# Macaron block (FFN, recurrent cell, FFN) in hand-synchronised engine streams: completion semaphores for the key and query broadcast loads, split by 16-step group

A Trainium2 kernel in raw Bass, reviewed for correctness before it was run.

## The reference

~~~python
import numpy as np
import jax
import jax.numpy as jnp
def _softmax(x, axis=-1):
    return jax.nn.softmax(x, axis=axis)
def _gelu(x):
    return jax.nn.gelu(x, approximate=True)
def _silu(x):
    return jax.nn.silu(x)
def _sigmoid(x):
    return jax.nn.sigmoid(x)
def _layernorm(x, axis=-1, eps=1e-05):
    m = jnp.mean(x, axis=axis, keepdims=True)
    v = jnp.var(x, axis=axis, keepdims=True)
    return (x - m) / jnp.sqrt(v + eps)
def _scatter_add(tgt, idx, src, axis=0):
    return tgt.at[idx].add(src)
def _segment_sum(src, seg, n):
    return jax.ops.segment_sum(src, seg, n)
kernel_name = 'mk_macaron_d1_jaxref_r8_3f96a9'
def setup_inputs(seed: int=0):
    np.random.seed(seed)
    _w = jnp.asarray
    def _L0_attn_setup():
        import jax, jax.numpy as jnp
        import numpy as np
        B, T, D = (8, 256, 128)
        H, N = (8, 32)
        def _xavier(key, shape, fan_in, fan_out):
            lim = float(np.sqrt(6.0 / (fan_in + fan_out)))
            return jax.random.uniform(key, shape, jnp.float32, -lim, lim)
        def _reference_tuple_inner(x, W_in, W_k, W_v, W_q, W_beta, b_beta, W_out):
            b, t, d = x.shape
            h, n = b_beta.shape
            xp = jax.nn.silu(jnp.einsum('btd,ed->bte', x, W_in))
            def proj(W):
                return jnp.einsum('btd,md->btm', xp, W).reshape(b, t, h, n).transpose(1, 0, 2, 3)
            k_all = proj(W_k)
            v_all = proj(W_v)
            q_all = proj(W_q)
            beta_all = jax.nn.sigmoid(proj(W_beta) + b_beta)
            S0 = jnp.zeros((b, h, n, n), x.dtype)
            def step(S, inp):
                k, v, q, beta = inp
                kn = k / (jnp.linalg.norm(k, axis=-1, keepdims=True) + 1e-06)
                retrieved = jnp.einsum('bhij,bhj->bhi', S, kn)
                delta = v - retrieved
                S = jnp.tanh(beta[..., None] * S + delta[..., None] * kn[..., None, :])
                Sq = jnp.einsum('bhij,bhj->bhi', S, q)
                out = Sq * jax.nn.silu(Sq)
                return (S, out)
            S_final, outs = jax.lax.scan(step, S0, (k_all, v_all, q_all, beta_all))
            cell_out = outs.transpose(1, 0, 2, 3).reshape(b, t, h * n)
            y = jnp.einsum('btm,dm->btd', cell_out, W_out)
            return (y, S_final)
        key = jax.random.key(seed)
        ks = jax.random.split(key, 8)
        x = jax.random.normal(ks[0], (B, T, D), jnp.float32)
        W_in = _xavier(ks[1], (D, D), D, D)
        W_k = _xavier(ks[2], (H * N, D), N, D)
        W_v = _xavier(ks[3], (H * N, D), N, D)
        W_q = _xavier(ks[4], (H * N, D), N, D)
        W_beta = _xavier(ks[5], (H * N, D), N, D)
        b_beta = jnp.full((H, N), 2.0, jnp.float32)
        W_out = _xavier(ks[6], (D, H * N), H * N, D)
        return {'x': x, 'W_in': W_in, 'W_k': W_k, 'W_v': W_v, 'W_q': W_q, 'W_beta': W_beta, 'b_beta': b_beta, 'W_out': W_out}
    _L0_attn_in = _L0_attn_setup()
    def _L0_ffn_setup():
        import jax, jax.numpy as jnp
        import numpy as np
        TOP_K = 8
        key = jax.random.key(seed)
        ks = jax.random.split(key, 6)
        B, S, D, F, E = (2, 128, 128, 64, 64)
        x = jax.random.normal(ks[0], (B, S, D), dtype=jnp.float32)
        centroids = jax.random.normal(ks[1], (E, D), dtype=jnp.float32) * 0.05
        expert_biases = jnp.zeros((E,), dtype=jnp.float32)
        Ws_up = jax.random.normal(ks[2], (D, F), dtype=jnp.float32) / np.sqrt(D)
        Ws_down = jax.random.normal(ks[3], (F, D), dtype=jnp.float32) / np.sqrt(F)
        W_up = jax.random.normal(ks[4], (E, D, F), dtype=jnp.float32) / np.sqrt(D)
        W_down = jax.random.normal(ks[5], (E, F, D), dtype=jnp.float32) / np.sqrt(F)
        return {'x': x, 'centroids': centroids, 'expert_biases': expert_biases, 'Ws_up': Ws_up, 'Ws_down': Ws_down, 'W_up': W_up, 'W_down': W_down}
    _L0_ffn_in = _L0_ffn_setup()
    _d = {'L0_attn_x': _L0_attn_in['x'], 'L0_attn_W_in': _L0_attn_in['W_in'], 'L0_attn_W_k': _L0_attn_in['W_k'], 'L0_attn_W_v': _L0_attn_in['W_v'], 'L0_attn_W_q': _L0_attn_in['W_q'], 'L0_attn_W_beta': _L0_attn_in['W_beta'], 'L0_attn_b_beta': _L0_attn_in['b_beta'], 'L0_attn_W_out': _L0_attn_in['W_out'], 'L0_ffn_centroids': _L0_ffn_in['centroids'], 'L0_ffn_expert_biases': _L0_ffn_in['expert_biases'], 'L0_ffn_Ws_up': _L0_ffn_in['Ws_up'], 'L0_ffn_Ws_down': _L0_ffn_in['Ws_down'], 'L0_ffn_W_up': _L0_ffn_in['W_up'], 'L0_ffn_W_down': _L0_ffn_in['W_down']}
    _x0 = _d['L0_attn_x']
    _d['L0_attn_x'] = jax.random.normal(jax.random.fold_in(jax.random.key(seed), 1), (2, 1024, 128), dtype=_x0.dtype)
    del _x0
    return _d
def reference(L0_attn_x, L0_attn_W_in, L0_attn_W_k, L0_attn_W_v, L0_attn_W_q, L0_attn_W_beta, L0_attn_b_beta, L0_attn_W_out, L0_ffn_centroids, L0_ffn_expert_biases, L0_ffn_Ws_up, L0_ffn_Ws_down, L0_ffn_W_up, L0_ffn_W_down):
    def _L0_attn_ref(x, W_in, W_k, W_v, W_q, W_beta, b_beta, W_out):
        import jax, jax.numpy as jnp
        import numpy as np
        B, T, D = (8, 256, 128)
        H, N = (8, 32)
        def _xavier(key, shape, fan_in, fan_out):
            lim = float(np.sqrt(6.0 / (fan_in + fan_out)))
            return jax.random.uniform(key, shape, jnp.float32, -lim, lim)
        def _reference_tuple_inner(x, W_in, W_k, W_v, W_q, W_beta, b_beta, W_out):
            b, t, d = x.shape
            h, n = b_beta.shape
            xp = jax.nn.silu(jnp.einsum('btd,ed->bte', x, W_in))
            def proj(W):
                return jnp.einsum('btd,md->btm', xp, W).reshape(b, t, h, n).transpose(1, 0, 2, 3)
            k_all = proj(W_k)
            v_all = proj(W_v)
            q_all = proj(W_q)
            beta_all = jax.nn.sigmoid(proj(W_beta) + b_beta)
            S0 = jnp.zeros((b, h, n, n), x.dtype)
            def step(S, inp):
                k, v, q, beta = inp
                kn = k / (jnp.linalg.norm(k, axis=-1, keepdims=True) + 1e-06)
                retrieved = jnp.einsum('bhij,bhj->bhi', S, kn)
                delta = v - retrieved
                S = jnp.tanh(beta[..., None] * S + delta[..., None] * kn[..., None, :])
                Sq = jnp.einsum('bhij,bhj->bhi', S, q)
                out = Sq * jax.nn.silu(Sq)
                return (S, out)
            S_final, outs = jax.lax.scan(step, S0, (k_all, v_all, q_all, beta_all))
            cell_out = outs.transpose(1, 0, 2, 3).reshape(b, t, h * n)
            y = jnp.einsum('btm,dm->btd', cell_out, W_out)
            return (y, S_final)
        return _reference_tuple_inner(x, W_in, W_k, W_v, W_q, W_beta, b_beta, W_out)[0]
    def _L0_ffn_ref(x, centroids, expert_biases, Ws_up, Ws_down, W_up, W_down):
        import jax, jax.numpy as jnp
        import numpy as np
        TOP_K = 8
        B, S, D = x.shape
        E = centroids.shape[0]
        T = B * S
        xf = x.reshape(T, D)
        shared = jax.nn.silu(xf @ Ws_up) @ Ws_down
        aff = xf @ centroids.T
        biased = aff + expert_biases
        _, idx = jax.lax.top_k(biased, TOP_K)
        sel = jnp.take_along_axis(aff, idx, axis=1)
        w = jax.nn.sigmoid(sel)
        w = w / (jnp.sum(w, axis=-1, keepdims=True) + 1e-08)
        cw = jnp.zeros((T, E), dtype=x.dtype).at[jnp.arange(T)[:, None], idx].add(w)
        h = jax.nn.silu(jnp.einsum('td,edf->etf', xf, W_up))
        y = jnp.einsum('etf,efd->etd', h, W_down)
        routed = jnp.einsum('etd,te->td', y, cw)
        return (shared + routed).reshape(B, S, D)
    x = L0_attn_x
    x = x + 0.5 * _L0_ffn_ref(_layernorm(x, axis=-1), L0_ffn_centroids, L0_ffn_expert_biases, L0_ffn_Ws_up, L0_ffn_Ws_down, L0_ffn_W_up, L0_ffn_W_down)
    x = x + _L0_attn_ref(_layernorm(x, axis=-1), L0_attn_W_in, L0_attn_W_k, L0_attn_W_v, L0_attn_W_q, L0_attn_W_beta, L0_attn_b_beta, L0_attn_W_out)
    x = x + 0.5 * _L0_ffn_ref(_layernorm(x, axis=-1), L0_ffn_centroids, L0_ffn_expert_biases, L0_ffn_Ws_up, L0_ffn_Ws_down, L0_ffn_W_up, L0_ffn_W_down)
    return x
_drawn_inputs = setup_inputs
def setup_inputs(seed=0):
    import zlib
    import numpy as np
    out = dict(_drawn_inputs(seed))
    spreads = {'L0_attn_b_beta': (2.0, 0.2), 'L0_ffn_expert_biases': (0.0, 0.1)}
    factors = {}
    for name, (base, spread) in spreads.items():
        noise = np.random.default_rng([zlib.crc32(name.encode()), seed]).standard_normal(out[name].shape)
        drawn = base * np.exp(spread * noise) if base else spread * noise
        out[name] = jnp.asarray(drawn.astype(out[name].dtype))
    for name, factor in factors.items():
        out[name] = (out[name] * factor).astype(out[name].dtype)
    return out
~~~

## The kernel before

This version failed with a semaphore race:

~~~text
SemaphoreRace: DVE (I-6175) waits for semaphore $125 kb_in >= 64, which can be met by SP (I-83) (incremented it to 16), SP (I-85) (incremented it to 32), SP (I-87) (incremented it to 48), SP (I-89) (incremented it to 64) and also by SP (I-95) (incremented it to 112), SP (I-97) (incremented it to 128), SP (I-99) (incremented it to 144), SP (I-101) (incremented it to 160): on hardware the wait may pass after either.
~~~

~~~python
from contextlib import ExitStack
import concourse.bass as bass
from concourse import mybir
F32 = mybir.dt.float32
ALU = mybir.AluOpType
ACT = mybir.ActivationFunctionType
AX = mybir.AxisListType
P = 128
D = 128
HEADS, N = 8, 32
M = HEADS * N
E, F = 64, 64
EC = E * F // P
B, T = 2, 1024
STEPS = 64
TILES = T // STEPS
G = 4
GRP = 16
NGRP = STEPS // GRP
RING = 32
HALF = STEPS // 2
W1 = N + 1
LN_EPS, NORM_EPS, SUM_EPS = 1e-5, 1e-6, 1e-8
CH = EC + 1
GD, GT, GA = 13, 3, 3
PD, PP, PT, PA = 9, 2, 3, 7
BCAST = 0
def macaron_program(nc, x, w_in, w_k, w_v, w_q, w_beta, b_beta, w_out, cent, ebias, ws_up, ws_down, w_up, w_down,
                    out, key_rows, query_rows):
    with ExitStack() as ctx:
        def sb(name, shape):
            return ctx.enter_context(nc.sbuf_tensor(name, shape, F32))
        def ps(name):
            return ctx.enter_context(nc.psum_tensor(name, [P, 512], F32))
        def sem(name):
            return ctx.enter_context(nc.semaphore(name))
        WU = sb("WU", [P, EC, 2, F])
        WD = sb("WD", [P, EC, D])
        WSU = sb("WSU", [P, F])
        WSD = sb("WSD", [F, D])
        CENT = sb("CENT", [P, E])
        EB = sb("EB", [P, E])
        WIN = sb("WIN", [P, D])
        WK = sb("WK", [P, M])
        WQ = sb("WQ", [P, M])
        WV = sb("WV", [P, M])
        WB = sb("WB", [P, M])
        WO = sb("WO", [P, 2, D])
        BB = sb("BB", [P, 2])
        IDENT = sb("IDENT", [P, P])
        SEL = sb("SEL", [E, E, F])
        POW = sb("POW", [P, 16])
        XA = sb("XA", [P, D])
        X1N = sb("X1N", [P, D])
        X1P = sb("X1P", [P, D])
        X2 = sb("X2", [P, D])
        OT = sb("OT", [P, D])
        XT = sb("XT", [P, 2, P])
        CT = sb("CT", [E, 2, P])
        HS = sb("HS", [P, 2, 2, P])
        HG = sb("HG", [P, 2, 2, P])
        HSH = sb("HSH", [F, 2, P])
        st = [sb(f"st{u}", [P, 6]) for u in range(3)]
        mv = [sb(f"mv{u}", [P, 2]) for u in range(3)]
        ve = [sb(f"ve{u}", [P, 1]) for u in range(3)]
        rstd = [sb(f"rstd{u}", [P, 1]) for u in range(3)]
        xn = [sb(f"xn{u}", [P, D]) for u in range(3)]
        biased = [sb(f"biased{u}", [P, E]) for u in range(2)]
        top8 = [sb(f"top8{u}", [P, 8]) for u in range(2)]
        rest = [sb(f"rest{u}", [P, E]) for u in range(2)]
        chosen = [sb(f"chosen{u}", [P, E]) for u in range(2)]
        th_aff = [sb(f"th_aff{u}", [P, E]) for u in range(2)]
        w2 = [sb(f"w2{u}", [P, E]) for u in range(2)]
        wsum = [sb(f"wsum{u}", [P, 3]) for u in range(2)]
        cw = [sb(f"cw{u}", [P, P]) for u in range(2)]
        XNT = sb("XNT", [P, P])
        XP = sb("XP", [P, P])
        KSQ = sb("KSQ", [P, M])
        KSS = sb("KSS", [P, 4, HEADS])
        KT = sb("KT", [P, HEADS, W1])
        QT = sb("QT", [P, M])
        VN = sb("VN", [P, 2, B, STEPS])
        BN = sb("BN", [P, 2, B, STEPS])
        BT = sb("BT", [P, 2, B, STEPS])
        KB = sb("KB", [P, STEPS, G, W1])
        QB = sb("QB", [P, STEPS, G, N])
        SR = sb("SR", [P, RING, G, W1])
        PR = sb("PR", [P, G, W1])
        DEL = sb("DEL", [P, G])
        WT = sb("WT", [P, G, N])
        QS = sb("QS", [P, G, N])
        UU = sb("UU", [P, G, N])
        PQ = sb("PQ", [P, STEPS, G, N])
        SQS = sb("SQS", [P, STEPS, G])
        CO = sb("CO", [P, 2, B, STEPS])
        up_ps = [ps("up0"), ps("up1")]
        acc = [ps("acc0"), ps("acc1")]
        cell_ps = ps("cell_ps")
        kq_ps = ps("kq_ps")
        vb_ps = ps("vb_ps")
        gate_ps = [ps("gate_ps"), vb_ps]
        weights_in = sem("weights_in")
        pool_consts, dve_consts = sem("pool_consts"), sem("dve_consts")
        x_in = sem("x_in")
        gd = [sem("gd0"), sem("gd1")]
        gp = [sem("gp0"), sem("gp1")]
        gt = [sem("gt0"), sem("gt1")]
        ga = [sem("ga0"), sem("ga1")]
        up_done, silu_done, gated, down_done = sem("up_done"), sem("silu_done"), sem("gated"), sem("down_done")
        x1_done, out_ready, out_stored = sem("x1_done"), sem("out_ready"), sem("out_stored")
        pd, pp, pt, pa = sem("pd"), sem("pp"), sem("pt"), sem("pa")
        k_stored, q_stored, kb_in, qb_in, v_placed, beta_placed = (sem(s) for s in (
            "k_stored", "q_stored", "kb_in", "qb_in", "v_placed", "beta_placed"))
        prod_done, delta_done, outer_done, u_done, s_done, bs_done, pq_done = (sem(s) for s in (
            "prod_done", "delta_done", "outer_done", "u_done", "s_done", "bs_done", "pq_done"))
        sq_done, osilu_done, co_done, y_done, x2_done = (sem(s) for s in (
            "sq_done", "osilu_done", "co_done", "y_done", "x2_done"))
        carried = sem("carried")
        def each_iteration(eng, body):
            body(0, (True, False, False))
            body(1, (True, True, False))
            with eng.Fori(2, TILES - 1) as k:
                body(k, (True, True, True))
            body(TILES - 1, (True, True, True))
            body(TILES, (False, True, True))
            body(TILES + 1, (False, False, True))
        def g_of(h):
            return slice(2 * h, 2 * h + 2)
        NW = 15
        block = ctx.enter_context(nc.Block())
        @block.sync
        def _(sp):
            sp.dma_start(XA[0:STEPS, :], x[0, 0:STEPS, :]).then_inc(x_in, 16)
            sp.dma_start(XA[STEPS:P, :], x[1, 0:STEPS, :]).then_inc(x_in, 16)
            for dst, src in ((CENT[:], cent), (EB[:], ebias.partition_broadcast(P)), (WSU[:], ws_up), (WSD[:], ws_down),
                             (WU[:], w_up.rearrange("(c m) d f -> d c m f", m=2)),
                             (WD[:], w_down.rearrange("(c m) f d -> (m f) c d", m=2)),
                             (WIN[:], w_in), (WK[:], w_k), (WQ[:], w_q), (WV[:], w_v), (WB[:], w_beta),
                             (WO[:], w_out.rearrange("(h p) d -> p h d", h=2)),
                             (BB[:], b_beta)):
                sp.dma_start(dst, src).then_inc(weights_in, 16)
            def iteration(k, has):
                if has[0]:
                    for b in range(B):
                        if b == 0:
                            sp.wait_ge(pd, k * PD + 8)
                        dst = key_rows.rearrange("s t (b h) w -> b t h s w", b=B)[b]
                        for h in range(2):
                            sp.dma_start(dst[:, h], KT[b * STEPS:(b + 1) * STEPS, 4 * h:4 * h + 4, :]).then_inc(k_stored, 16)
                    for b in range(B):
                        if b == 0:
                            sp.wait_ge(pa, k * PA + 4)
                        dst = query_rows.rearrange("s t (b h) w -> b t h s w", b=B)[b]
                        for h in range(2):
                            sp.dma_start(dst[:, h], QT[b * STEPS:(b + 1) * STEPS, 128 * h:128 * h + 128].rearrange(
                                "t (s w) -> t s w", s=4)).then_inc(q_stored, 16)
                    sp.wait_ge(x1_done, 2 * k + 2)
                    sp.sem_inc(carried, 1)
                    if not isinstance(k, int) or k + 1 < TILES:
                        for b in range(B):
                            sp.dma_start(XA[b * STEPS:(b + 1) * STEPS, :],
                                         x[b, bass.ds((k + 1) * STEPS, STEPS), :]).then_inc(x_in, 16)
                if has[2]:
                    sp.wait_ge(out_ready, k - 1)
                    sp.sem_inc(carried, 1)
                    for b in range(B):
                        sp.dma_start(out[b, bass.ds((k - 2) * STEPS, STEPS), :],
                                     OT[b * STEPS:(b + 1) * STEPS, :]).then_inc(out_stored, 16)
                if has[0]:
                    sp.wait_ge(k_stored, 64 * (k + 1))
                    sp.wait_ge(q_stored, 64 * (k + 1))
                    for r in range(NGRP):
                        if has[1]:
                            sp.wait_ge(pq_done, (k - 1) * STEPS + GRP * (r + 1))
                        for s in range(4):
                            rows = slice(N * s, N * s + N)
                            steps = slice(GRP * r, GRP * r + GRP)
                            sp.dma_start(KB[rows, steps, :, :].rearrange("p t g w -> p (t g w)"),
                                         key_rows[s, steps].rearrange("t g w -> (t g w)").partition_broadcast(N)).then_inc(kb_in, 16)
                            sp.dma_start(QB[rows, steps, :, :].rearrange("p t g w -> p (t g w)"),
                                         query_rows[s, steps].rearrange("t g w -> (t g w)").partition_broadcast(N)).then_inc(qb_in, 16)
                    sp.wait_ge(kb_in, 64 * NGRP * (k + 1))
                    sp.wait_ge(qb_in, 64 * NGRP * (k + 1))
                    sp.sem_inc(carried, 1)
            each_iteration(sp, iteration)
            sp.wait_ge(out_stored, 32 * TILES)
        @block.gpsimd
        def _(pool):
            pool.memset(IDENT[:], 0.0).then_inc(pool_consts, 1)
            pool.memset(POW[:, 0:8], -0.5)
            pool.memset(POW[:, 8:16], 0.5).then_inc(pool_consts, 1)
            pool.wait_ge(pool_consts, 2)
            pool.affine_select(out=IDENT[:], in_=IDENT[:], compare_op=ALU.not_equal, fill=1.0, base=0,
                               pattern=[[-1, P]], channel_multiplier=1).then_inc(pool_consts, 1)
            pool.wait_ge(pool_consts, 3)
            pool.tensor_copy(SEL[:], IDENT[0:E, 0:E].unsqueeze(2).to_broadcast([E, E, F])).then_inc(pool_consts, 1)
            def iteration(k, has):
                for u, j in ((1, k - 2), (0, k)):
                    if has[2 if u else 0]:
                        pool.wait_ge(gd[u], j * GD + 3)
                        pool.tensor_tensor(rstd[u][:], ve[u][:], POW[:, 0:1], ALU.pow).then_inc(gp[u], 1)
                if has[0]:
                    pool.wait_ge(pd, k * PD + 3)
                    pool.tensor_tensor(rstd[2][:], ve[2][:], POW[:, 0:1], ALU.pow).then_inc(pp, 1)
                    pool.wait_ge(pd, k * PD + 5)
                    pool.tensor_tensor(KSS[:, 1, :], KSS[:, 0, :], POW[:, 8:16], ALU.pow).then_inc(pp, 1)
            each_iteration(pool, iteration)
        @block.tensor
        def _(pe):
            pe.wait_ge(weights_in, 16 * 13)
            pe.wait_ge(pool_consts, 4)
            pe.wait_ge(dve_consts, 2)
            def gate_step(u, j, n):
                if n == 1:
                    pe.wait_ge(gd[u], j * GD + 4)
                    pe.transpose(gate_ps[u][:, 0:P], xn[u][:], IDENT[:]).then_inc(gt[u], 1)
                elif n == 2:
                    pe.wait_ge(ga[u], j * GA + 1)
                    pe.matmul(gate_ps[u][:, P:P + E], XT[:, u, :], CENT[:], start=True, stop=True).then_inc(gt[u], 1)
                elif n == 3:
                    pe.wait_ge(gd[u], j * GD + 13)
                    pe.transpose(gate_ps[u][:, 0:P], cw[u][:], IDENT[:]).then_inc(gt[u], 1)
            def up(k, e):
                if e >= 2:
                    pe.wait_ge(silu_done, k * CH + e - 1)
                    pe.wait_ge(gated, k * EC + e - 1)
                if e < EC:
                    pe.matmul(up_ps[e % 2][:, 0:256], WU[:, e, :, :], XT[:, :, :], start=True, stop=True)
                    pe.matmul(up_ps[e % 2][:, 256:512], SEL[:, 2 * e:2 * e + 2, :],
                              CT[:, :, :], start=True, stop=True).then_inc(up_done, 1)
                else:
                    pe.matmul(up_ps[e % 2][0:F, 0:256], WSU[:], XT[:, :, :], start=True, stop=True).then_inc(up_done, 1)
            def down(k, e):
                if e < EC:
                    pe.wait_ge(gated, k * EC + e + 1)
                    for u in range(2):
                        ins = pe.matmul(acc[u][:, 0:D], HG[:, e % 2, u, :], WD[:, e, :], start=(e == 0), stop=False)
                else:
                    pe.wait_ge(silu_done, k * CH + e + 1)
                    for u in range(2):
                        ins = pe.matmul(acc[u][:, 0:D], HSH[:, u, :], WSD[:], start=False, stop=True)
                ins.then_inc(down_done, 1)
            def cell_inputs(k, n):
                if n == 1:
                    pe.wait_ge(pd, k * PD + 4)
                    pe.transpose(cell_ps[:, 384:512], xn[2][:], IDENT[:]).then_inc(pt, 1)
                elif n == 2:
                    pe.wait_ge(pa, k * PA + 1)
                    pe.matmul(gate_ps[0][:, 384:512], WIN[:], XNT[:], start=True, stop=True).then_inc(pt, 1)
                elif n == 3:
                    pe.wait_ge(pa, k * PA + 2)
                    pe.matmul(kq_ps[:, 0:M], XP[:], WK[:], start=True, stop=True)
                    pe.matmul(kq_ps[:, M:2 * M], XP[:], WQ[:], start=True, stop=True)
                    for h in range(2):
                        pe.matmul(vb_ps[:, P * h:P * h + P], WV[:, P * h:P * h + P], XP[:], start=True, stop=True)
                        ins = pe.matmul(vb_ps[:, M + P * h:M + P * h + P], WB[:, P * h:P * h + P], XP[:], start=True, stop=True)
                    ins.then_inc(pt, 1)
            def row_sums(j, half):
                pe.wait_ge(pq_done, j * STEPS + HALF * (half + 1))
                for c in range(N):
                    ins = pe.matmul(cell_ps[:, P * half:P * half + P],
                                    IDENT[:], PQ[:, HALF * half:HALF * half + HALF, :, c],
                                    start=(c == 0), stop=(c == N - 1))
                ins.then_inc(sq_done, 1)
            def cell_output(j):
                pe.wait_ge(co_done, j + 1)
                for h in range(2):
                    ins = pe.matmul(cell_ps[:, 256:384], CO[:, h, :, :], WO[:, h, :],
                                    start=(h == 0), stop=(h == 1))
                ins.then_inc(y_done, 1)
            def iteration(k, has):
                if has[2]:
                    cell_output(k - 2)
                for n in (1, 2, 3):
                    if has[2]:
                        gate_step(1, k - 2, n)
                    if has[0]:
                        gate_step(0, k, n)
                if has[2]:
                    pe.wait_ge(ga[1], (k - 2) * GA + 3)
                if has[0]:
                    pe.wait_ge(ga[0], k * GA + 3)
                up(k, 0)
                up(k, 1)
                for e in range(CH):
                    down(k, e)
                    if e + 2 < CH:
                        up(k, e + 2)
                if has[0]:
                    for n in (1, 2, 3):
                        cell_inputs(k, n)
                if has[1]:
                    row_sums(k - 1, 0)
                    row_sums(k - 1, 1)
            each_iteration(pe, iteration)
        @block.scalar
        def _(act):
            act.preload_act_table_set("silu_and_others")
            act.wait_ge(weights_in, 16 * 13)
            act.wait_ge(dve_consts, 2)
            def gate_step(u, j, n):
                if n == 1:
                    act.wait_ge(gt[u], j * GT + 1)
                    act.copy(XT[:, u, :], gate_ps[u][:, 0:P]).then_inc(ga[u], 1)
                elif n == 2:
                    act.wait_ge(gt[u], j * GT + 2)
                    act.activation(th_aff[u][:], gate_ps[u][:, P:P + E], ACT.Tanh, scale=0.5).then_inc(ga[u], 1)
                elif n == 3:
                    act.wait_ge(gt[u], j * GT + 3)
                    act.copy(CT[:, u, :], gate_ps[u][0:E, 0:P]).then_inc(ga[u], 1)
            def silu(k, e):
                act.wait_ge(up_done, k * CH + e + 1)
                if e < EC:
                    if e >= 2:
                        act.wait_ge(gated, k * EC + e - 1)
                    act.activation(HS[:, e % 2, :, :], up_ps[e % 2][:, 0:256], ACT.Silu).then_inc(silu_done, 1)
                else:
                    act.activation(HSH[:], up_ps[e % 2][0:F, 0:256], ACT.Silu).then_inc(silu_done, 1)
            def cell_inputs(k, n):
                if n == 1:
                    act.wait_ge(pt, k * PT + 1)
                    act.copy(XNT[:], cell_ps[:, 384:512]).then_inc(pa, 1)
                elif n == 2:
                    act.wait_ge(pt, k * PT + 2)
                    act.activation(XP[:], gate_ps[0][:, 384:512], ACT.Silu).then_inc(pa, 1)
                elif n == 3:
                    act.wait_ge(pt, k * PT + 3)
                    act.activation(KSQ[:], kq_ps[:, 0:M], ACT.Square).then_inc(pa, 1)
                elif n == 4:
                    if not isinstance(k, int) or k >= 1:
                        act.wait_ge(q_stored, 64 * k)
                    act.copy(QT[:], kq_ps[:, M:2 * M]).then_inc(pa, 1)
                elif n == 5:
                    if not isinstance(k, int) or k >= 1:
                        act.wait_ge(v_placed, NGRP * k)
                    act.copy(VN[:].rearrange("p h b t -> p (h b t)"), vb_ps[:, 0:M]).then_inc(pa, 1)
                elif n in (6, 7):
                    h = n - 6
                    if n == 6 and (not isinstance(k, int) or k >= 1):
                        act.wait_ge(beta_placed, k)
                    act.activation(BN[:, h, :, :].rearrange("p b t -> p (b t)"), vb_ps[:, M + P * h:M + P * h + P], ACT.Tanh,
                                   bias=HB[:, h:h + 1], scale=0.5).then_inc(pa, 1)
            HB = sb("HB", [P, 2])
            half_bias = sem("half_bias")
            act.mul(HB[:], BB[:], 0.5).then_inc(half_bias, 1)
            act.wait_ge(half_bias, 1)
            def decayed(j, t, h):
                act.wait_ge(s_done, j * 2 * STEPS + 2 * t + h + 1)
                for hh in range(2):
                    g = 2 * h + hh
                    ins = act.activation(QS[:, g, :], SR[:, (t - 1) % RING, g, 0:N], ACT.Identity,
                                         scale=BT[:, hh, h, t:t + 1])
                ins.then_inc(bs_done, 1)
            def new_state(j, t, h):
                act.wait_ge(u_done, j * 2 * STEPS + 2 * t + h + 1)
                act.activation(SR[:, t % RING, g_of(h), 0:N], UU[:, g_of(h), :], ACT.Tanh).then_inc(s_done, 1)
            def iteration(k, has):
                if has[2]:
                    act.wait_ge(sq_done, 2 * (k - 1))
                    act.activation(SQS[:].rearrange("p t g -> p (t g)"), cell_ps[:, 0:256], ACT.Silu).then_inc(osilu_done, 1)
                for n in (1, 2, 3):
                    if has[2]:
                        gate_step(1, k - 2, n)
                    if has[0]:
                        gate_step(0, k, n)
                for e in range(CH):
                    silu(k, e)
                if has[0]:
                    for n in range(1, PA + 1):
                        cell_inputs(k, n)
                if has[1]:
                    act.wait_ge(beta_placed, k)
                    for h in range(2):
                        decayed(k - 1, 0, h)
                    for t in range(STEPS):
                        for h in range(2):
                            new_state(k - 1, t, h)
                            if t + 1 < STEPS:
                                decayed(k - 1, t + 1, h)
            each_iteration(act, iteration)
        @block.vector
        def _(dve):
            dve.memset(SR[:], 0.0).then_inc(dve_consts, 1)
            dve.memset(KT[:, :, N:W1], 0.0)
            dve.memset(XT[:], 0.0)
            for u in range(2):
                dve.memset(cw[u][:, E:P], 0.0)
            dve.memset(CT[:], 0.0).then_inc(dve_consts, 1)
            dve.wait_ge(dve_consts, 1)
            dve.memset(SR[:, :, :, N:W1], 1.0).then_inc(s_done, 2)
            dve.wait_ge(weights_in, 16 * 13)
            def steady():
                dve.sem_inc(carried, 1)
            def normalise(u, src, n, done, per, j):
                if n == 1:
                    dve.bn_stats(st[u][:], src).then_inc(done, 1)
                elif n == 2:
                    dve.wait_ge(done, j * per + 1)
                    steady()
                    dve.bn_aggr(mv[u][:], st[u][:]).then_inc(done, 1)
                elif n == 3:
                    dve.wait_ge(done, j * per + 2)
                    dve.tensor_scalar(ve[u][:], mv[u][:, 1:2], LN_EPS, None, ALU.add).then_inc(done, 1)
                elif n == 4:
                    dve.tensor_scalar(xn[u][:], src, mv[u][:, 0:1], rstd[u][:], ALU.subtract, ALU.mult).then_inc(done, 1)
            def gate_step(u, j, n):
                src, done = (X2 if u else XA)[:], gd[u]
                if n == 1:
                    if u:
                        dve.wait_ge(x2_done, j + 1)
                    else:
                        dve.wait_ge(x_in, 32 * (j + 1))
                if n == 4:
                    dve.wait_ge(gp[u], j + 1)
                if n <= 4:
                    normalise(u, src, n, done, GD, j)
                elif n == 5:
                    dve.wait_ge(ga[u], j * GA + 2)
                    dve.tensor_tensor(biased[u][:], gate_ps[u][:, P:P + E], EB[:], ALU.add).then_inc(done, 1)
                elif n == 6:
                    dve.wait_ge(done, j * GD + 5)
                    steady()
                    dve.max(top8[u][:], biased[u][:]).then_inc(done, 1)
                elif n == 7:
                    dve.wait_ge(done, j * GD + 6)
                    steady()
                    dve.match_replace(rest[u][:], top8[u][:], biased[u][:], -3.0e38).then_inc(done, 1)
                elif n == 8:
                    dve.wait_ge(done, j * GD + 7)
                    dve.tensor_tensor(chosen[u][:], rest[u][:], biased[u][:], ALU.not_equal).then_inc(done, 1)
                elif n == 9:
                    dve.wait_ge(done, j * GD + 8)
                    dve.scalar_tensor_tensor(w2[u][:], th_aff[u][:], 1.0, chosen[u][:], ALU.add, ALU.mult).then_inc(done, 1)
                elif n == 10:
                    dve.wait_ge(done, j * GD + 9)
                    dve.tensor_reduce(wsum[u][:, 0:1], w2[u][:], AX.X, ALU.add).then_inc(done, 1)
                elif n == 11:
                    dve.wait_ge(done, j * GD + 10)
                    dve.tensor_scalar(wsum[u][:, 1:2], wsum[u][:, 0:1], 0.5, SUM_EPS, ALU.mult, ALU.add).then_inc(done, 1)
                elif n == 12:
                    dve.wait_ge(done, j * GD + 11)
                    dve.reciprocal(wsum[u][:, 2:3], wsum[u][:, 1:2]).then_inc(done, 1)
                elif n == 13:
                    dve.wait_ge(done, j * GD + 12)
                    dve.tensor_scalar(cw[u][:, 0:E], w2[u][:], wsum[u][:, 2:3], 0.5, ALU.mult, ALU.mult).then_inc(done, 1)
            def gate(k, e):
                dve.wait_ge(silu_done, k * CH + e + 1)
                if e >= 2:
                    dve.wait_ge(down_done, k * CH + e - 1)
                dve.tensor_tensor(HG[:, e % 2, :, :].rearrange("p u t -> p (u t)"), HS[:, e % 2, :, :].rearrange("p u t -> p (u t)"),
                                  up_ps[e % 2][:, 256:512], ALU.mult).then_inc(gated, 1)
            def ffn_sums(k, has):
                dve.wait_ge(down_done, (k + 1) * CH)
                if has[0]:
                    if not isinstance(k, int) or k >= 1:
                        dve.tensor_copy(X1P[:], X1N[:]).then_inc(x1_done, 1)
                    else:
                        dve.memset(X1P[:], 0.0).then_inc(x1_done, 1)
                    dve.wait_ge(x1_done, 2 * k + 1)
                    dve.scalar_tensor_tensor(X1N[:], acc[0][:, 0:D], 0.5, XA[:], ALU.mult, ALU.add).then_inc(x1_done, 1)
                if has[2]:
                    if not isinstance(k, int) or k > 2:
                        dve.wait_ge(out_stored, 32 * (k - 2))
                    dve.scalar_tensor_tensor(OT[:], acc[1][:, 0:D], 0.5, X2[:], ALU.mult, ALU.add).then_inc(out_ready, 1)
            def cell_inputs(k, n):
                if n == 1:
                    dve.wait_ge(x1_done, 2 * k + 2)
                if n == 4:
                    dve.wait_ge(pp, k * PP + 1)
                if n <= 4:
                    normalise(2, X1N[:], n, pd, PD, k)
                elif n == 5:
                    dve.wait_ge(pa, k * PA + 3)
                    dve.tensor_reduce(KSS[:, 0, :], KSQ[:].rearrange("p (h n) -> p h n", h=HEADS), AX.X, ALU.add).then_inc(pd, 1)
                elif n == 6:
                    dve.wait_ge(pp, k * PP + 2)
                    dve.tensor_scalar(KSS[:, 2, :], KSS[:, 1, :], NORM_EPS, -1.0, ALU.add, ALU.mult).then_inc(pd, 1)
                elif n == 7:
                    dve.wait_ge(pd, k * PD + 6)
                    dve.reciprocal(KSS[:, 3, :], KSS[:, 2, :]).then_inc(pd, 1)
                elif n == 8:
                    if not isinstance(k, int) or k >= 1:
                        dve.wait_ge(k_stored, 64 * k)
                    dve.wait_ge(pa, k * PA + 4)
                    dve.wait_ge(pd, k * PD + 7)
                    dve.tensor_tensor(KT[:, :, 0:N], kq_ps[:, 0:M].rearrange("p (h n) -> p h n", h=HEADS),
                                      KSS[:, 3, :].unsqueeze(2).to_broadcast([P, HEADS, N]), ALU.mult).then_inc(pd, 1)
                elif n == 9:
                    dve.wait_ge(pa, k * PA + 7)
                    dve.tensor_scalar(BN[:], BN[:], 0.5, 0.5, ALU.mult, ALU.add).then_inc(pd, 1)
            def place(k):
                dve.wait_ge(pd, k * PD + 9)
                dve.tensor_copy(BT[:], BN[:]).then_inc(beta_placed, 1)
                for r in range(NGRP):
                    dve.wait_ge(kb_in, 64 * (NGRP * k + r + 1))
                    for b in range(B):
                        steps = slice(GRP * r, GRP * r + GRP)
                        ins = dve.tensor_copy(KB[:, steps, 2 * b:2 * b + 2, N], VN[:, :, b, steps].rearrange("p h t -> p t h"))
                    ins.then_inc(v_placed, 1)
            def n_of(j, t, h):
                return j * 2 * STEPS + 2 * t + h + 1
            def prod(j, t, h):
                if h == 0 and t % GRP == 0:
                    dve.wait_ge(v_placed, NGRP * j + t // GRP + 1)
                dve.wait_ge(s_done, n_of(j, t, h))
                dve.tensor_tensor(PR[:, g_of(h), :], SR[:, (t - 1) % RING, g_of(h), :], KB[:, t, g_of(h), :],
                                  ALU.mult).then_inc(prod_done, 1)
            def delta(j, t, h):
                dve.wait_ge(prod_done, n_of(j, t, h))
                dve.tensor_reduce(DEL[:, g_of(h)], PR[:, g_of(h), :], AX.X, ALU.add).then_inc(delta_done, 1)
            def outer(j, t, h):
                dve.wait_ge(delta_done, n_of(j, t, h))
                dve.tensor_tensor(WT[:, g_of(h), :], KB[:, t, g_of(h), 0:N],
                                  DEL[:, g_of(h)].unsqueeze(2).to_broadcast([P, 2, N]), ALU.mult).then_inc(outer_done, 1)
            def add(j, t, h):
                dve.wait_ge(outer_done, n_of(j, t, h))
                dve.wait_ge(bs_done, n_of(j, t, h))
                dve.tensor_tensor(UU[:, g_of(h), :], QS[:, g_of(h), :], WT[:, g_of(h), :], ALU.subtract).then_inc(u_done, 1)
            def times_q(j, t):
                if t == 0:
                    dve.wait_ge(qb_in, 64 * NGRP * (j + 1))
                if t % HALF == 0 and (not isinstance(j, int) or j >= 1):
                    dve.wait_ge(sq_done, 2 * (j - 1) + t // HALF + 1)
                dve.wait_ge(s_done, n_of(j, t, 1) + 2)
                dve.tensor_tensor(PQ[:, t, :, :], SR[:, t % RING, :, 0:N], QB[:, t, :, :], ALU.mult).then_inc(pq_done, 1)
            def iteration(k, has):
                if has[2]:
                    j = k - 2
                    dve.wait_ge(osilu_done, j + 1)
                    dve.tensor_tensor(CO[:].rearrange("p h b t -> p t b h"), SQS[:].rearrange("p t (b h) -> p t b h", b=B),
                                      cell_ps[:, 0:256].rearrange("p (t b h) -> p t b h", b=B, h=2), ALU.mult).then_inc(co_done, 1)
                    dve.wait_ge(y_done, j + 1)
                    x1 = X1N if isinstance(k, int) and k > TILES else X1P
                    dve.tensor_tensor(X2[:], cell_ps[:, 256:384], x1[:], ALU.add).then_inc(x2_done, 1)
                for n in range(1, GD + 1):
                    if has[2]:
                        gate_step(1, k - 2, n)
                    if has[0]:
                        gate_step(0, k, n)
                for e in range(EC):
                    gate(k, e)
                ffn_sums(k, has)
                if has[0]:
                    for n in range(1, PD + 1):
                        cell_inputs(k, n)
                if has[1]:
                    j = k - 1
                    for t in range(STEPS):
                        prod(j, t, 0)
                        if t:
                            add(j, t - 1, 1)
                        delta(j, t, 0)
                        outer(j, t, 0)
                        if t:
                            times_q(j, t - 1)
                        prod(j, t, 1)
                        add(j, t, 0)
                        delta(j, t, 1)
                        outer(j, t, 1)
                    add(j, STEPS - 1, 1)
                    times_q(j, STEPS - 1)
                if has[0]:
                    place(k)
            each_iteration(dve, iteration)
def kernel(L0_attn_x, L0_attn_W_in, L0_attn_W_k, L0_attn_W_v, L0_attn_W_q, L0_attn_W_beta, L0_attn_b_beta, L0_attn_W_out,
           L0_ffn_centroids, L0_ffn_expert_biases, L0_ffn_Ws_up, L0_ffn_Ws_down, L0_ffn_W_up, L0_ffn_W_down):
    import numpy as np
    import concourse.bacc as bacc
    from concourse.bass_utils import run_bass_kernel_spmd
    nc = bacc.Bacc("TRN2", target_bir_lowering=False, num_devices=1)
    laid_out = {
        "x": L0_attn_x, "w_in": L0_attn_W_in.T, "w_k": L0_attn_W_k.T, "w_v": L0_attn_W_v.T, "w_q": L0_attn_W_q.T,
        "w_beta": L0_attn_W_beta.T, "b_beta": L0_attn_b_beta.reshape(2, P).T, "w_out": L0_attn_W_out.T, "cent": L0_ffn_centroids.T,
        "ebias": L0_ffn_expert_biases, "ws_up": L0_ffn_Ws_up, "ws_down": L0_ffn_Ws_down, "w_up": L0_ffn_W_up,
        "w_down": L0_ffn_W_down,
    }
    arrays, args = {}, []
    for name, a in laid_out.items():
        a = np.ascontiguousarray(a)
        arrays[f"in_{name}"] = a
        args.append(nc.dram_tensor(f"in_{name}", a.shape, F32, kind="ExternalInput").ap())
    args.append(nc.dram_tensor("out_y", (B, T, D), F32, kind="ExternalOutput").ap())
    args.append(nc.dram_tensor("key_rows", (4, STEPS, G, W1), F32, kind="Internal").ap())
    args.append(nc.dram_tensor("query_rows", (4, STEPS, G, N), F32, kind="Internal").ap())
    macaron_program(nc, *args)
    r = run_bass_kernel_spmd(nc, [arrays], core_ids=[0])
    return r.results[0]["out_y"]
~~~

## The change

The kernel pipelines three stages over 16 tiles of 64 steps: the first FFN on tile k, the recurrence on tile k-1 and the second FFN on tile k-2. Keys and queries go through DRAM and are broadcast back into `KB` and `QB` in four 16-step groups. This version gives each group its own pair of semaphores, `kb_in[r]` and `qb_in[r]`, so that a wait on a group counts only that group's four loads. `times_q` now waits for its queries group by group, and SP drains all eight semaphores before it ends an iteration.

~~~diff
--- before.py
+++ after.py
@@ -108,10 +108,11 @@
         ga = [sem("ga0"), sem("ga1")]
         up_done, silu_done, gated, down_done = sem("up_done"), sem("silu_done"), sem("gated"), sem("down_done")
         x1_done, out_ready, out_stored = sem("x1_done"), sem("out_ready"), sem("out_stored")
         pd, pp, pt, pa = sem("pd"), sem("pp"), sem("pt"), sem("pa")
-        k_stored, q_stored, kb_in, qb_in, v_placed, beta_placed = (sem(s) for s in (
-            "k_stored", "q_stored", "kb_in", "qb_in", "v_placed", "beta_placed"))
+        k_stored, q_stored, v_placed, beta_placed = (sem(s) for s in ("k_stored", "q_stored", "v_placed", "beta_placed"))
+        kb_in = [sem(f"kb_in{r}") for r in range(NGRP)]
+        qb_in = [sem(f"qb_in{r}") for r in range(NGRP)]
         prod_done, delta_done, outer_done, u_done, s_done, bs_done, pq_done = (sem(s) for s in (
             "prod_done", "delta_done", "outer_done", "u_done", "s_done", "bs_done", "pq_done"))
         sq_done, osilu_done, co_done, y_done, x2_done = (sem(s) for s in (
             "sq_done", "osilu_done", "co_done", "y_done", "x2_done"))
@@ -175,13 +176,14 @@
                         for s in range(4):
                             rows = slice(N * s, N * s + N)
                             steps = slice(GRP * r, GRP * r + GRP)
                             sp.dma_start(KB[rows, steps, :, :].rearrange("p t g w -> p (t g w)"),
-                                         key_rows[s, steps].rearrange("t g w -> (t g w)").partition_broadcast(N)).then_inc(kb_in, 16)
+                                         key_rows[s, steps].rearrange("t g w -> (t g w)").partition_broadcast(N)).then_inc(kb_in[r], 16)
                             sp.dma_start(QB[rows, steps, :, :].rearrange("p t g w -> p (t g w)"),
-                                         query_rows[s, steps].rearrange("t g w -> (t g w)").partition_broadcast(N)).then_inc(qb_in, 16)
-                    sp.wait_ge(kb_in, 64 * NGRP * (k + 1))
-                    sp.wait_ge(qb_in, 64 * NGRP * (k + 1))
+                                         query_rows[s, steps].rearrange("t g w -> (t g w)").partition_broadcast(N)).then_inc(qb_in[r], 16)
+                    for r in range(NGRP):
+                        sp.wait_ge(kb_in[r], 64 * (k + 1))
+                        sp.wait_ge(qb_in[r], 64 * (k + 1))
                     sp.sem_inc(carried, 1)
             each_iteration(sp, iteration)
             sp.wait_ge(out_stored, 32 * TILES)
         @block.gpsimd
@@ -491,9 +493,9 @@
             def place(k):
                 dve.wait_ge(pd, k * PD + 9)
                 dve.tensor_copy(BT[:], BN[:]).then_inc(beta_placed, 1)
                 for r in range(NGRP):
-                    dve.wait_ge(kb_in, 64 * (NGRP * k + r + 1))
+                    dve.wait_ge(kb_in[r], 64 * (k + 1))
                     for b in range(B):
                         steps = slice(GRP * r, GRP * r + GRP)
                         ins = dve.tensor_copy(KB[:, steps, 2 * b:2 * b + 2, N], VN[:, :, b, steps].rearrange("p h t -> p t h"))
                     ins.then_inc(v_placed, 1)
@@ -516,10 +518,10 @@
                 dve.wait_ge(outer_done, n_of(j, t, h))
                 dve.wait_ge(bs_done, n_of(j, t, h))
                 dve.tensor_tensor(UU[:, g_of(h), :], QS[:, g_of(h), :], WT[:, g_of(h), :], ALU.subtract).then_inc(u_done, 1)
             def times_q(j, t):
-                if t == 0:
-                    dve.wait_ge(qb_in, 64 * NGRP * (j + 1))
+                if t % GRP == 0:
+                    dve.wait_ge(qb_in[t // GRP], 64 * (j + 1))
                 if t % HALF == 0 and (not isinstance(j, int) or j >= 1):
                     dve.wait_ge(sq_done, 2 * (j - 1) + t // HALF + 1)
                 dve.wait_ge(s_done, n_of(j, t, 1) + 2)
                 dve.tensor_tensor(PQ[:, t, :, :], SR[:, t % RING, :, 0:N], QB[:, t, :, :], ALU.mult).then_inc(pq_done, 1)
~~~

## The check

The check is the build for the chip, then a run in the instruction-level simulator with its race detector on. The run must end, and the outputs must be finite and agree with the reference within bounds. The ways it can end:

A. it passes
B. a data race: two accesses to the same memory (SBUF, PSUM or DRAM) that nothing orders, a PSUM bank conflict among them
C. a semaphore race: a wait that different increments can meet, or an increment or clear that is not ordered with a wait and can change what the wait sees
D. deadlock or hang: instructions wait on each other for ever, whether the build finds the cycle, the simulator stops, or the run times out
E. NaN or inf turns up in an output or on the way
F. wrong values: finite, but they differ from the reference by more than the check allows
G. a read of memory that was never written or still holds another tile's data, or an access out of bounds
H. the build refuses the kernel: no space, an operand or instruction that the hardware rules do not allow, or a check of the builder such as low-precision accumulation
I. the chip stops the program with an error

## The review, before the run

**The new semaphores.** In iteration k, `kb_in[r]` and `qb_in[r]` each receive four loads of 16, so they stand at 64(k+1).
- `place` waits `kb_in[r], 64 * (k + 1)`. Nothing else is in flight on that semaphore, so all four loads are needed. The Trainium skill's DMA page asks for one semaphore per in-flight slot, and this now holds.
- The next increments to `kb_in[r]` come in SP's iteration k+1. They follow SP's own wait for 64(k+1) and `pq_done >= k*STEPS + GRP*(r+1)`. DVE reaches that count only after `place(k)`.
- `times_q` with j = k-1 waits `qb_in[t // GRP], 64 * (j + 1)`, which is iteration j's loads. SP reloads group r only after `pq_done` passes the group's last step.
- Six more semaphores make about 49.

**Other DMA semaphores.** `x_in` gets 32 per tile; the next pair is issued after `x1_done >= 2k+2`. `k_stored` and `q_stored` get 64 per tile and are waited in full. `out_stored` gets 32 per tile; `OT` is rewritten after `32 * (k - 2)`, and the final wait is 512. No wait has two batches open at once.

**DRAM scratch.** `key_rows` and `query_rows` are read after both stored counts. They are rewritten only after SP has waited on all eight load semaphores. Safe.

**KB and QB reuse.** `times_q(t)` is issued after `outer(t, 1)`, so `pq_done` at the group's end covers every read of that group. The V column is written after the load and guarded by `v_placed`.

**Recurrence counts.** The initial memset adds 2 to `s_done`. State (t-1, h) therefore arrives at 128j+2t+h+1, which is `n_of(j,t,h)`, and `times_q` needs `n_of(j,t,1)+2`. `u_done`, `bs_done` and `outer_done` advance in issue order. ACT's order (`new_state(t,h)`, then `decayed(t+1,h)`) and DVE's order (`add(t-1,1)` before `times_q(t-1)`) leave no cycle. `UU`, `QS`, `WT`, `DEL` and `PR` are each released through `u_done` or `s_done`. Ring slot 31 carries the state into the next tile, since 63 % 32 = 31.

**PSUM.** Eight tensors fill eight banks.
- `cell_ps`: row sums, then ACT's Silu (`osilu_done`), DVE's product (`co_done`), PE's output (`y_done`), DVE's add, PE's transpose behind `pd`, and ACT's copy (`pa+1`). Every change of engine has a wait.
- `vb_ps` doubles as `gate_ps[1]`. ACT's last read is `pa` 7, which DVE waits for before the next `gd[1]` that releases PE.
- `up_ps` is freed by `silu_done` and `gated`. `acc` is freed because `gate(k+1,0)` follows `ffn_sums(k)` on DVE.
- Accumulation groups in one bank never overlap in time.

**Edges.** `X1P` holds tile k-2 when `X2` is formed, and k = 17 takes `X1N`. At k = 0 and 1 the u=1 halves of `XT` and `CT` are zero. At k = 16 and 17 the u=0 halves are stale but finite, and `acc[0]` is not read.

**Layout and algebra.** Head 4h+s maps to partition 32s+i and g = 2b+h consistently in `KT`, `QT`, `VN`, `BT`, `CO` and `WO`. `KT` holds -kn, so the 33-wide sum gives v - S·kn, and `QS - WT` gives beta·S + delta·kn. The tanh forms of sigmoid are right.

**Numerics.** All fp32. Top-8 near-ties could flip an expert for an isolated token, more likely in the second FFN.

**Least trust.** Everything from iteration 1 on, the recurrence and the register-valued waits inside `Fori`. The earlier version stopped at the first `place`, so no run had exercised them. On paper the counts close.

A 0.77, B 0.05, C 0.05, D 0.03, E 0.01, F 0.05, G 0.01, H 0.02, I 0.01

Forecast: A

## The result

The version passed the check.

## Why

**What the earlier run decides.** The version before used one `kb_in` for all four groups and stopped on "DVE (I-6175) waits for semaphore $125 kb_in >= 64". The old expression `64 * (NGRP * k + r + 1)` equals 64 only at k = 0, r = 0. Each key load adds 16 and each group has four loads, so 16 to 64 is group 0, 80 to 128 is group 1 and 144 to 192 is group 2. The listed 112 and 128 are therefore group 1, and 144 and 160 are group 2. In iteration 0 `has[1]` is false, so SP skips the `pq_done` wait and issues all sixteen key loads with no wait between them. The wait could then pass on a mixture of groups, while `place` writes into group 0 of `KB`.

**Why the key waits hold now.** Only group r's four loads raise `kb_in[r]`, so after iteration k it stands at 64(k+1). `dve.wait_ge(kb_in[r], 64 * (k + 1))` needs all four. The next increments wait behind `sp.wait_ge(pq_done, (k - 1) * STEPS + GRP * (r + 1))` in the following trip. DVE reaches that count in its recurrence, after the `place` that held the wait.

**Why the query waits hold.** `times_q` waits `qb_in[t // GRP], 64 * (j + 1)` at steps 0, 16, 32 and 48. SP refills group r only after `pq_done` has passed the group's last step, so the wait is over before the semaphore moves again.

The old query wait asked for the whole count of 256(j+1). By the code it was sound with one semaphore, and the tool text does not name it. The split lets `times_q` start once the first group's query loads are in; by then `place` has already waited for all four key groups.

**Buffers behind the semaphores.**
- `times_q(t)` follows `outer(t, 1)` on DVE, so the same `pq_done` count covers the last reads of `KB` and `QB` in the group.
- `key_rows` and `query_rows` are rewritten only after SP's loop over all eight semaphores. Before that, `k_stored` and `q_stored` order the stores ahead of the loads.
- The value column goes into `KB` after the load, and `v_placed` holds `prod` until it is there.

**Recurrence.** The memset of the ones column adds 2 to `s_done`, so `n_of(j, t, h)` names state t-1. Slot 31 carries the state across tiles, because 63 % 32 and -1 % 32 are both 31.

**Small slips that would break it (not run).**
- Old counts on the new semaphores: at k = 0, r = 1 the wait would be for 128. `kb_in[1]` would stop at 64, because its next load waits for `pq_done` counts that come after `place(0)`. That is a deadlock.
- Per-group query waits on one shared `qb_in`, with no `place` waits on the key loads ahead of them: the earlier fault again, on queries.
- Keeping only the t = 0 wait, on `qb_in[0]`: no line would order DVE's reads of group 3 after its last load.

**What stays open.** The tool text lists 112 to 160 but not 80 and 96, and nothing shown says why. The pass gives no margin on the values and does not show whether the query split was needed.

## On a chip

By the Trainium skill's page "ScalarE: Activation LUTs", Silu and Tanh come from piecewise tables built to an error budget, and a small difference in the second FFN's input could flip a near-tie in the top-8 choice. The real timing of the broadcast loads and of the register-valued waits in `Fori` is not run on a chip; the ordering argument there rests on the code and on the simulator's race detector.

## The review in hindsight

The forecast was right. The deciding step was to follow each new semaphore to its next increment: four loads of 16 per iteration, then SP's own wait and the `pq_done` gate, which DVE reaches "only after `place(k)`". That closes the reported fault for keys and shows that the finer query waits do not bring it back. The count of 49 semaphores also agrees with the declarations.

One sentence goes further than the evidence: "The earlier version stopped at the first `place`, so no run had exercised them." The value 64 does place the reported wait at k = 0, r = 0, but nothing shown says how far the other engines had run or when the detector reports.

The hand-over of `HS`, `HG`, `XT` and `CT` between ACT, DVE and PE was not listed. The waits on `up_done`, `silu_done`, `gated`, `down_done`, `ga` and `gt` cover it.

## What to carry to other kernels

When several groups of DMA loads are in flight on one semaphore, a wait for part of the total can be met by the wrong group's increments; give each group its own semaphore and wait for its full count. After such a split, recompute every wait expression, since the old running total no longer applies. Then check that the next increment of each group's semaphore is issued only after its issuer has waited for the present count, or after the last wait on that count has passed.
